# Attention phase: causal masking moved to GpSimd, probability ring enlarged, value product delayed by two pairs, and loads and sums rescheduled

A Trainium2 kernel in raw Bass, reviewed for correctness before it was run.

## The reference

~~~python
import numpy as np
import jax
import jax.numpy as jnp
def _softmax(x, axis=-1):
    return jax.nn.softmax(x, axis=axis)
def _gelu(x):
    return jax.nn.gelu(x, approximate=True)
def _silu(x):
    return jax.nn.silu(x)
def _sigmoid(x):
    return jax.nn.sigmoid(x)
def _layernorm(x, axis=-1, eps=1e-05):
    m = jnp.mean(x, axis=axis, keepdims=True)
    v = jnp.var(x, axis=axis, keepdims=True)
    return (x - m) / jnp.sqrt(v + eps)
def _scatter_add(tgt, idx, src, axis=0):
    return tgt.at[idx].add(src)
def _segment_sum(src, seg, n):
    return jax.ops.segment_sum(src, seg, n)
kernel_name = 'mk_adaln_d1_jaxref_r4_15fa87'
def setup_inputs(seed: int=0):
    np.random.seed(seed)
    _w = jnp.asarray
    def _L0_attn_setup():
        import jax, jax.numpy as jnp
        import numpy as np
        import math
        B, L, D, H = (32, 128, 1024, 32)
        HD = D // H
        key = jax.random.key(seed)
        ks = jax.random.split(key, 9)
        s = 1.0 / math.sqrt(D)
        return {'x': jax.random.normal(ks[0], (B, L, D), jnp.float32), 'Wq': jax.random.normal(ks[1], (D, D), jnp.float32) * s, 'bq': jax.random.normal(ks[2], (D,), jnp.float32) * s, 'Wk': jax.random.normal(ks[3], (D, D), jnp.float32) * s, 'bk': jax.random.normal(ks[4], (D,), jnp.float32) * s, 'Wv': jax.random.normal(ks[5], (D, D), jnp.float32) * s, 'bv': jax.random.normal(ks[6], (D,), jnp.float32) * s, 'Wo': jax.random.normal(ks[7], (D, D), jnp.float32) * s, 'bo': jax.random.normal(ks[8], (D,), jnp.float32) * s}
    _L0_attn_in = _L0_attn_setup()
    def _L0_ffn_setup():
        import jax, jax.numpy as jnp
        import numpy as np
        LORA_SCALE = 16.0 / jnp.sqrt(16.0)
        TOP_K = 2
        key = jax.random.key(seed)
        k1, k2, k3, k4 = jax.random.split(key, 4)
        B_, S, D, O, E, R = (4, 512, 1024, 1024, 4, 16)
        x = jax.random.normal(k1, (B_, S, D), dtype=jnp.float32)
        router_w = jax.random.normal(k2, (E, D), dtype=jnp.float32) * 0.02
        A = jax.random.normal(k3, (E, R, D), dtype=jnp.float32) * 0.02
        B = jax.random.normal(k4, (O,), dtype=jnp.float32)
        B = jax.random.normal(k4, (E, O, R), dtype=jnp.float32) * 0.02
        return {'x': x, 'router_w': router_w, 'A': A, 'B': B}
    _L0_ffn_in = _L0_ffn_setup()
    _L0_c = _w((lambda *s: np.random.randn(*s).astype(np.float32) * 0.05)(4, 1024))
    _L0_wmod = _w((lambda *s: np.random.randn(*s).astype(np.float32) * 0.05)(1024, 6 * 1024) * 1024 ** (-0.5))
    _d = {'L0_attn_x': _L0_attn_in['x'], 'L0_attn_Wq': _L0_attn_in['Wq'], 'L0_attn_bq': _L0_attn_in['bq'], 'L0_attn_Wk': _L0_attn_in['Wk'], 'L0_attn_bk': _L0_attn_in['bk'], 'L0_attn_Wv': _L0_attn_in['Wv'], 'L0_attn_bv': _L0_attn_in['bv'], 'L0_attn_Wo': _L0_attn_in['Wo'], 'L0_attn_bo': _L0_attn_in['bo'], 'L0_ffn_router_w': _L0_ffn_in['router_w'], 'L0_ffn_A': _L0_ffn_in['A'], 'L0_ffn_B': _L0_ffn_in['B'], 'L0_c': _L0_c, 'L0_wmod': _L0_wmod}
    _x0 = _d['L0_attn_x']
    _d['L0_attn_x'] = jax.random.normal(jax.random.fold_in(jax.random.key(seed), 1), (4, 1024, 1024), dtype=_x0.dtype)
    del _x0
    return _d
def reference(L0_attn_x, L0_attn_Wq, L0_attn_bq, L0_attn_Wk, L0_attn_bk, L0_attn_Wv, L0_attn_bv, L0_attn_Wo, L0_attn_bo, L0_ffn_router_w, L0_ffn_A, L0_ffn_B, L0_c, L0_wmod):
    def _L0_attn_ref(x, Wq, bq, Wk, bk, Wv, bv, Wo, bo):
        import jax, jax.numpy as jnp
        import numpy as np
        import math
        B, L, D, H = (32, 128, 1024, 32)
        HD = D // H
        b, l, d = x.shape
        h, hd = (H, HD)
        q = (x @ Wq.T + bq).reshape(b, l, h, hd).transpose(0, 2, 1, 3)
        k = (x @ Wk.T + bk).reshape(b, l, h, hd).transpose(0, 2, 1, 3)
        v = (x @ Wv.T + bv).reshape(b, l, h, hd).transpose(0, 2, 1, 3)
        scores = jnp.einsum('bhqd,bhkd->bhqk', q, k) / math.sqrt(hd)
        causal = jnp.tril(jnp.ones((l, l), bool))
        scores = jnp.where(causal, scores, -jnp.inf)
        att = jax.nn.softmax(scores, axis=-1)
        out = jnp.einsum('bhqk,bhkd->bhqd', att, v)
        out = out.transpose(0, 2, 1, 3).reshape(b, l, d)
        return out @ Wo.T + bo
    def _L0_ffn_ref(x, router_w, A, B):
        import jax, jax.numpy as jnp
        import numpy as np
        LORA_SCALE = 16.0 / jnp.sqrt(16.0)
        TOP_K = 2
        D = x.shape[-1]
        flat = x.reshape(-1, D)
        logits = flat @ router_w.T
        topk_vals, topk_idx = jax.lax.top_k(logits, TOP_K)
        sparse = jnp.full_like(logits, -jnp.inf)
        rows = jnp.arange(logits.shape[0])[:, None]
        sparse = sparse.at[rows, topk_idx].set(topk_vals)
        gates = jax.nn.softmax(sparse, axis=-1)
        mid = jnp.einsum('tf,erf->ter', flat, A)
        all_deltas = jnp.einsum('ter,eor->teo', mid, B) * LORA_SCALE
        delta = jnp.einsum('te,teo->to', gates, all_deltas)
        return delta.reshape(*x.shape[:-1], -1)
    x = L0_attn_x
    mod = (_silu(L0_c) @ L0_wmod).reshape(L0_c.shape[0], 6, 1, -1)
    sa, ca, ga, sb, cb, gb = (mod[:, 0], mod[:, 1], mod[:, 2], mod[:, 3], mod[:, 4], mod[:, 5])
    ga = (2 * (ga >= 0) - 1) * jnp.maximum(jnp.abs(ga), 0.25)
    gb = (2 * (gb >= 0) - 1) * jnp.maximum(jnp.abs(gb), 0.25)
    h = _layernorm(x, axis=-1) * (1 + ca) + sa
    x = x + ga * _L0_attn_ref(h, L0_attn_Wq, L0_attn_bq, L0_attn_Wk, L0_attn_bk, L0_attn_Wv, L0_attn_bv, L0_attn_Wo, L0_attn_bo)
    h = _layernorm(x, axis=-1) * (1 + cb) + sb
    x = x + gb * _L0_ffn_ref(h, L0_ffn_router_w, L0_ffn_A, L0_ffn_B)
    return x
_drawn_inputs = setup_inputs
def setup_inputs(seed=0):
    import zlib
    import numpy as np
    out = dict(_drawn_inputs(seed))
    spreads = {}
    factors = {'L0_attn_bq': 61.738, 'L0_attn_bk': 64.0, 'L0_attn_bv': 6.779, 'L0_attn_bo': 7.477}
    for name, (base, spread) in spreads.items():
        noise = np.random.default_rng([zlib.crc32(name.encode()), seed]).standard_normal(out[name].shape)
        drawn = base * np.exp(spread * noise) if base else spread * noise
        out[name] = jnp.asarray(drawn.astype(out[name].dtype))
    for name, factor in factors.items():
        out[name] = (out[name] * factor).astype(out[name].dtype)
    return out
~~~

## The kernel before

This version passed the check below.

Parts that the change does not touch are left out, as marked.

~~~python
from contextlib import ExitStack
import numpy as np
import concourse.bass as bass
from concourse import mybir
F32 = mybir.dt.float32
F32R = mybir.dt.float32r
BF16 = mybir.dt.bfloat16
ALU = mybir.AluOpType
ACT = mybir.ActivationFunctionType
AX = mybir.AxisListType
P = 128
BANK = 512
HEADS = 32
EPS = 1e-5
LORA_SCALE = 4.0
MASKED = -3.0e38
def wait_apart(eng, sem, value, tally):
    eng.wait_ge(sem, value)
    eng.sem_inc(tally, 1)
class Chain:
    def __init__(self, eng, sem, tally, base=0):
        self.eng, self.sem, self.tally, self.value = eng, sem, tally, base
# ... lines 23 to 26 left out
def adaln_block(nc, x, Wq, bq, Wk, bk, Wv, bv, Wo, bo, router_w, lora_a, lora_b, c, wmod, out):
    NB, L, D = x.shape
    KT = D // P
    TT = L // P
    HD = D // HEADS
    HG = P // HD
    E, R, _ = lora_a.shape
    ER = E * R
    NR = ER + E
    QC = L // BANK
    NG = NB * KT
    SCALE = float(HD) ** -0.5
    QK_ROWS = 3 * HD
    SHIFT_ROW = QK_ROWS
    assert HD == 32 and L == 1024 and D == 1024
    gate_rows = nc.dram_tensor("gate_rows", [NB, 2, D], F32).ap()
    mod_rows = nc.dram_tensor("mod_rows", [NB, 6 * D], F32).ap()
    w_cols = nc.dram_tensor("w_cols", [3, KT, P, D], F32).ap()
    qk_split = nc.dram_tensor("qk_split", [NG, 4, P, L], F32).ap()
    v_tok = nc.dram_tensor("v_tok", [NG, P, TT, P], F32).ap()
    att_raw = nc.dram_tensor("att_raw", [NB, KT, P, L], F32).ap()
    att_sum = nc.dram_tensor("att_sum", [NB, KT, HG, L], F32).ap()
    att_inv = nc.dram_tensor("att_inv", [NB, KT, HG, L], F32).ap()
    with ExitStack() as top:
        def keep(name, shape, dt=F32):
            return top.enter_context(nc.sbuf_tensor(name, shape, dt))
# ... lines 53 to 58 left out
        tally = top.enter_context(nc.semaphore("tally"))
        with ExitStack() as early:
            xn = early.enter_context(nc.sbuf_tensor("xn", [P, TT, D], F32))
            x_loaded = [early.enter_context(nc.semaphore(f"x_loaded{i}")) for i in range(QC)]
# ... lines 63 to 70 left out
def prepare(nc, s):
# ... lines 72 to 74 left out
    MC = 2 * D // BANK
    CB = NB * KT
    MR = 2 * KT * NB
    with ExitStack() as ctx:
        def sb(name, shape, dt=F32):
            return ctx.enter_context(nc.sbuf_tensor(name, shape, dt))
        def sem(name):
            return ctx.enter_context(nc.semaphore(name))
# ... lines 83 to 91 left out
        ps_small = ctx.enter_context(nc.psum_tensor("ps_small", [P, BANK], F32))
        ps_mod = ctx.enter_context(nc.psum_tensor("ps_mod", [P, BANK], F32))
# ... lines 94 to 179 left out
def project(nc, s):
# ... lines 181 to 183 left out
    NH = KT * QC
    UNITS = 3 * QC
    ORDER = (2, 0, 1)
    with ExitStack() as ctx:
        def sb(name, shape, dt=F32):
            return ctx.enter_context(nc.sbuf_tensor(name, shape, dt))
        def sem(name):
            return ctx.enter_context(nc.semaphore(name))
# ... lines 192 to 211 left out
        ps_h = [ctx.enter_context(nc.psum_tensor(f"ps_h{i}", [P, BANK], F32)) for i in range(2)]
        ps_u = [ctx.enter_context(nc.psum_tensor(f"ps_u{i}", [P, BANK], F32)) for i in range(2)]
        ps_v = [ctx.enter_context(nc.psum_tensor(f"ps_v{i}", [P, BANK], F32)) for i in range(QC)]
        ps_w = ctx.enter_context(nc.psum_tensor("ps_w", [P, KT, P], F32))
        weights = [s[("Wq", "Wk", "Wv")[w]] for w in ORDER]
        SEG = BANK // P
# ... lines 218 to 240 left out
        def batches(eng, body):
# ... lines 242 to 244 left out
            body(NB - 1, last=True)
        def groups(eng, body, *cuts):
            for part, (lo, hi) in enumerate(zip((0,) + cuts, cuts + (KT,))):
                if hi - lo == 1:
# ... lines 249 to 253 left out
        def _(sp):
# ... lines 255 to 259 left out
            for m in range(3):
                sp.wait_ge(w_turned, m + 1)
                load_natural(sp, m, 1)
                keep(0, m)
            def batch(b, first=False, last=False):
                if not last:
                    wait_apart(sp, h_turned, NH * (b + 1), tally)
                    load_x(sp, b + 1)
                else:
                    load_mod(sp, 0)
                def group(g, part):
                    n = b * KT + g
                    def refill(m):
# ... lines 273 to 284 left out
                    wait_apart(sp, v_copied, QC * (n + 2), tally)
                    sp.dma_start(v_tok[n], v_out[:]).then_inc(v_stored, 16)
                    refill(0)
                    sp.wait_ge(unit_free, UNITS * n + 4 + 2)
                    sp.dma_start(qk_split[n, 0], qk_hi[:, 0].bitcast(F32)).then_inc(q_stored, 16)
                    sp.dma_start(qk_split[n, 1], qk_lo[:, 0].bitcast(F32)).then_inc(q_stored, 16)
                    refill(1)
                    sp.wait_ge(unit_free, UNITS * n + 6 + 2)
                    sp.dma_start(qk_split[n, 2], qk_hi[:, 1].bitcast(F32)).then_inc(k_stored, 16)
                    sp.dma_start(qk_split[n, 3], qk_lo[:, 1].bitcast(F32)).then_inc(k_stored, 16)
                    refill(2)
                    if last and part < 2:
# ... lines 297 to 311 left out
        @block.gpsimd
        def _(pool):
            nc.gpsimd.memset(minus_half[:], -0.5).then_inc(half_set, 1)
            pool.wait_ge(half_set, 1)
            def rsqrt(tile):
                pool.wait_ge(var_ready, tile + 1)
                nc.gpsimd.tensor_tensor(rstd[:], mean_var[:, 1:2], minus_half[:, 0:1], ALU.pow).then_inc(rstd_ready, 1)
            def batch(b, first=False, last=False):
                for i in range(NH):
                    half, k = divmod(i, KT)
                    pool.wait_ge(h_hi_done, NH * b + i + 1)
                    cols = slice(half * BANK, (half + 1) * BANK)
                    nc.gpsimd.tensor_tensor(h_lo[:, k, cols], h_full[:, i % 3], h_hi[:, k, cols].bitcast(F32), ALU.subtract).then_inc(h_lo_done, 1)
                def group(g, part):
                    if not (last and part == 1):
                        for m in range(3):
# ... lines 328 to 331 left out
            def weights_lo(n, m):
                pool.wait_ge(w_hi_done, 3 * n + m + 1)
                nc.gpsimd.tensor_tensor(w_lo[:, m], w_raw[:, m], w_hi[:, m].bitcast(F32), ALU.subtract).then_inc(w_lo_done, 1)
            half = TT // QC
            for i in range(QC):
                pool.wait_ge(var_ready, (i + 1) * half)
                tiles = slice(i * half, (i + 1) * half)
                nc.gpsimd.tensor_tensor(first_rstd[:, tiles], first_mv[:, tiles, 1], minus_half[:, tiles], ALU.pow).then_inc(rstd_ready, half)
            for m in range(3):
                weights_lo(0, m)
            batches(pool, batch)
        @block.scalar
        def _(act):
# ... lines 345 to 347 left out
            def split_hi(n, g, u):
# ... lines 349 to 352 left out
                bias = bias_col[:, bass.ds(ORDER[m] * KT + g, 1)]
                nc.scalar.activation(qk_hi[:, m - 1, ch * BANK:(ch + 1) * BANK], ps_u[u % 2][:], ACT.Identity, bias=bias, scale=1.0).then_inc(hi_done, 1)
            def copy_v(n, ch):
                act.wait_ge(v_turned, QC * n + ch + 1)
# ... lines 357 to 373 left out
            for m in range(3):
                weights_hi(0, m, True)
            def batch(b, first=False, last=False):
                for i in range(NH):
                    half, k = divmod(i, KT)
                    act.wait_ge(h_full_done, NH * b + i + 1 + 2)
                    nc.scalar.activation(h_hi[:, k, half * BANK:(half + 1) * BANK], h_full[:, i % 3], ACT.Copy).then_inc(h_hi_done, 1)
                def group(g, part):
                    n = b * KT + g
                    copied = first and part == 0
# ... lines 384 to 399 left out
        def _(dve):
# ... lines 401 to 403 left out
            def layernorm(tile, t):
# ... lines 405 to 412 left out
                nc.vector.tensor_scalar(src, src, mean_var[:, 0:1], rstd[:], ALU.subtract, ALU.mult).then_inc(xn_ready, 1)
            def batch(b, first=False, last=False):
                cols = mod1_col[:].rearrange("p (b v k) -> p b v k", b=NB, v=2)
                for i in range(NH):
# ... lines 417 to 419 left out
                    nc.vector.tensor_scalar(h_full[:, i % 3], ps_h[i % 2][:], cols[:, b, 1, k:k + 1], cols[:, b, 0, k:k + 1],
                                            ALU.mult, ALU.add).then_inc(h_full_done, 1)
                with dve.Fori(0, KT) as g:
                    n = b * KT + g
                    for u in range(UNITS):
                        if last and u == UNITS - 1:
                            wait_apart(dve, mod_done, g + 1, tally)
                            for j in range(SEG):
                                part = slice(32 * j, 32 * j + NB)
                                nc.vector.tensor_copy(rows[part, bass.ds(g, 1)], ps_w[part, 0:1]).then_inc(rows_ready, 1)
                        m, ch = divmod(u, QC)
                        bias = bias_col[:, bass.ds(ORDER[m] * KT + g, 1)]
                        if m == 0:
                            dve.wait_ge(unit_done, UNITS * n + u + 1)
                            dve.wait_ge(v_copied, QC * n + ch + 1)
                            nc.vector.tensor_scalar(v_feat[:, ch], ps_u[u % 2][:], bias, None, ALU.add).then_inc(unit_free, 1)
                        else:
                            dve.wait_ge(hi_done, (UNITS - QC) * n + u - QC + 1)
                            part = slice(ch * BANK, (ch + 1) * BANK)
                            nc.vector.scalar_tensor_tensor(qk_lo[:, m - 1, part], ps_u[u % 2][:], bias, qk_hi[:, m - 1, part].bitcast(F32),
                                                           ALU.add, ALU.subtract).then_inc(unit_free, 1)
                    if not last:
                        for i in range(QC):
# ... lines 443 to 462 left out
        def _(pe):
# ... lines 464 to 470 left out
            for m in range(3):
                turn_w(0, m)
            def batch(b, first=False, last=False):
                for i in range(NH):
                    half, k = divmod(i, KT)
# ... lines 476 to 478 left out
                    for t in range(BANK // P):
                        done = nc.tensor.transpose(ps_h[i % 2][:, t * P:(t + 1) * P], xn[:, half * (BANK // P) + t, k * P:(k + 1) * P], ident[:])
                    done.then_inc(h_turned, 1)
                def group(g, part):
                    n = b * KT + g
                    turn = first and part == 0
# ... lines 485 to 509 left out
                    if last:
                        pe.wait_ge(wm_loaded, 16 * (g + 1))
                        wait_apart(pe, rows_ready, SEG * g + SEG, tally)
                        for k in range(KT):
                            for j in range(SEG):
                                done = nc.tensor.matmul(ps_w[32 * j:32 * j + NB, 0], silu_c[:, k], wm[:, k, j * P:(j + 1) * P],
                                                        start=k == 0, stop=k == KT - 1)
                        done.then_inc(mod_done, 1)
                    unit(3)
                    unit(4)
# ... lines 520 to 527 left out
def attend(nc, s):
# ... lines 529 to 531 left out
    SLOTS = 3
    CT = BANK // P
    steps = [(ch, j) for ch in reversed(range(QC)) for j in range((ch + 1) * CT)]
    NSTEP = len(steps)
    PAIRS = NSTEP // 2
    LONG = (QC * CT)
    PBUF = 6
    RB = 3
    ADDS = LONG - 1
    assert QC == 2 and NSTEP % PBUF == 0 and steps[LONG][1] == 0
    def heads_of(i, ch):
        together = 2 if ch == i // CT and i % CT < 2 else 1
        return [tuple(range(h, h + together)) for h in range(0, HG, together)]
    high = [(i, ch, hs) for i in range(CT, TT) for ch in range(QC) for hs in heads_of(i, ch)]
    low = [(i, 0, hs) for i in range(CT) for hs in heads_of(i, 0)]
    EARLY = len(low) // 2
    LAG = 3
    def strewn(t):
        out = [("row", t) + u for u in low[EARLY:]] if t >= 0 else []
        ahead = [("row", t + 1) + u for u in high + low[:EARLY]] if t + 1 < NG else []
        turn_low = [("turn", t, 0)] if t >= 0 else []
        out += ahead[:LAG] + turn_low + ahead[LAG:len(high) + LAG]
        return out + ([("turn", t + 1, 1)] + ahead[len(high) + LAG:] if ahead else [])
    def per_slot(t):
        todo, out = strewn(t), []
        for n in range(2 * NSTEP):
            few = 3 if n in (0, NSTEP) else 2
            out.append(todo[:few])
            todo = todo[few:]
        assert not todo
        return out
    ring = strewn(-1)
    for t in range(NG + 1):
        slots = per_slot(t) if t < NG else [[]] * (2 * NSTEP)
        for n, items in enumerate(slots):
            ring += items
            if n in (3, 7) and t > 0:
                ring.append(("sum", t - 1, 0 if n == 3 else 1))
    place = {use: n for n, use in enumerate(ring)}
    rows_upto, sums_upto = {}, {}
    for use in ring:
        if use[0] == "sum":
            sums_upto[use] = len(sums_upto) + 1
        else:
            rows_upto[use] = len(rows_upto) + 1
    with ExitStack() as ctx:
        def sb(name, shape, dt=F32):
            return ctx.enter_context(nc.sbuf_tensor(name, shape, dt))
        def sem(name):
            return ctx.enter_context(nc.semaphore(name))
# ... lines 582 to 596 left out
        ps_s = [ctx.enter_context(nc.psum_tensor(f"ps_s{i}", [P, 2, BANK], F32)) for i in range(2)]
        ps_r = [ctx.enter_context(nc.psum_tensor(f"ps_r{i}", [P, BANK], F32)) for i in range(RB)]
        ps_o = ctx.enter_context(nc.psum_tensor("ps_o", [P, BANK], F32))
        const_ready, mask_ready, pool_const = sem("const_ready"), sem("mask_ready"), sem("pool_const")
        qkv_loaded = [sem(f"qkv_loaded{i}") for i in range(SLOTS)]
        row_done, row_free, max_ready = sem("row_done"), sem("row_free"), sem("max_ready")
        shift_ready = [sem(f"shift_ready{i}") for i in range(QC)]
        shift_loaded = [sem(f"shift_loaded{i}") for i in range(QC)]
        score_done, exp_done = sem("score_done"), sem("exp_done")
        weighed, o_done, o_copied = sem("weighed"), sem("o_done"), sem("o_copied")
        added_up, sum_done, sum_copied = sem("added_up"), sem("sum_done"), sem("sum_copied")
        att_stored = [sem(f"att_stored{i}") for i in range(QC)]
        sums_stored = [sem(f"sums_stored{i}") for i in range(QC)]
        block = ctx.enter_context(nc.Block())
        def bank_of(use):
            return ps_r[place[use] % RB]
        def offset(k):
            ch, j = steps[k]
            return max(j * P - ch * BANK, 0)
        @block.sync
        def _(sp):
            def load(t):
                slot, done = t % SLOTS, qkv_loaded[t % SLOTS]
                for at, part in ((0, 0), (1, 1), (2, 0)):
                    sp.dma_start(q_st[slot][at * HD:(at + 1) * HD].bitcast(F32), qk_split[t, part].rearrange("(h d) n -> d h n", d=HD)).then_inc(done, 16)
                for at, part in ((0, 2), (1, 2), (2, 3)):
                    sp.dma_start(k_st[slot][at * HD:(at + 1) * HD].bitcast(F32), qk_split[t, part].rearrange("(h d) n -> d h n", d=HD)).then_inc(done, 16)
                sp.dma_start(v_sb[slot][:], v_tok[t]).then_inc(done, 16)
            def load_shift(t, ch):
                sp.wait_ge(shift_ready[ch], t + 1)
                for h in range(HG):
                    dst = q_st[t % SLOTS][SHIFT_ROW:SHIFT_ROW + 1, h, ch * BANK:(ch + 1) * BANK].bitcast(F32)
                    sp.dma_start(dst, shift[ch][h * CT:(h + 1) * CT, :].bitcast(F32)).then_inc(shift_loaded[ch], 16)
            def store_att(t, ch):
                sp.wait_ge(o_copied, 2 * t + 2 - ch)
                sp.dma_start(att_raw[t // KT, t % KT, :, ch * BANK:(ch + 1) * BANK], att[:, ch]).then_inc(att_stored[ch], 16)
            def store_sums(t, ch):
                sp.wait_ge(sum_copied, sums_upto["sum", t, ch])
                sp.dma_start(att_sum[t // KT, t % KT, :, ch * BANK:(ch + 1) * BANK], sums[::HD, ch]).then_inc(sums_stored[ch], 16)
            load(0)
            load(1)
            load_shift(0, 1)
            for t in range(NG):
                if t + 2 < NG:
                    if t > 0:
                        sp.wait_ge(weighed, PAIRS * t)
                    load(t + 2)
                if t > 0:
                    store_att(t - 1, 0)
                    store_sums(t - 1, 0)
                load_shift(t, 0)
                if t > 0:
                    store_sums(t - 1, 1)
                store_att(t, 1)
                if t + 1 < NG:
                    load_shift(t + 1, 1)
            store_att(NG - 1, 0)
            store_sums(NG - 1, 0)
            store_sums(NG - 1, 1)
            for ch in range(QC):
                sp.wait_ge(att_stored[ch], 16 * NG)
                sp.wait_ge(sums_stored[ch], 16 * NG)
        @block.gpsimd
        def _(pool):
            nc.gpsimd.memset(mask_b[:], 0.0).then_inc(pool_const, 1)
            nc.gpsimd.memset(row_mask[:], 0.0).then_inc(pool_const, 1)
            nc.gpsimd.tensor_copy(ident_b[:], ident[:]).then_inc(mask_ready, 1)
            pool.wait_ge(pool_const, 2)
            nc.gpsimd.affine_select(out=mask_b[:], in_=mask_b[:], compare_op=ALU.is_ge, fill=MASKED, base=0,
                                    pattern=[[-1, P]], channel_multiplier=1).then_inc(mask_ready, 1)
            last_block = row_mask[:, BANK - P:BANK]
            nc.gpsimd.affine_select(out=last_block, in_=last_block, compare_op=ALU.is_ge, fill=MASKED, base=0,
                                    pattern=[[-1, P]], channel_multiplier=1).then_inc(mask_ready, 1)
            nc.gpsimd.memset(ones[:], 1.0).then_inc(const_ready, 1)
            pool.wait_ge(mask_ready, 3)
            pool.wait_ge(const_ready, 1)
            for i in range(SLOTS):
                nc.gpsimd.memset(k_st[i][SHIFT_ROW:SHIFT_ROW + 1].bitcast(F32), 1.0).then_inc(const_ready, 1)
            pool.wait_ge(const_ready, SLOTS + 1)
            for t in range(NG):
                total = added[t % 2]
                for k in range(1, LONG):
                    off = offset(k)
                    pool.wait_ge(exp_done, 2 * (NSTEP * t + k + 1))
                    if k == 1:
                        if t > 1:
                            pool.wait_ge(sum_done, sums_upto["sum", t - 2, 1])
                        so_far = prob[:, 0]
                    else:
                        pool.wait_ge(added_up, ADDS * t + k - 1)
                        so_far = total[:, :, off:]
                    nc.gpsimd.tensor_tensor(total[:, :, off:], so_far, prob[:, k % PBUF, :, off:], ALU.add).then_inc(added_up, 1)
        @block.scalar
        def _(act):
            def copy_o(t, ch):
                act.wait_ge(o_done, 2 * t + 2 - ch)
                if t > 0:
                    act.wait_ge(att_stored[ch], 16 * t)
                nc.scalar.activation(att[:, ch], ps_o[:], ACT.Copy).then_inc(o_copied, 1)
            def copy_sums(t, ch):
                act.wait_ge(sum_done, sums_upto["sum", t, ch])
                if t > 0:
                    act.wait_ge(sums_stored[ch], 16 * t)
                nc.scalar.activation(sums[:, ch], bank_of(("sum", t, ch))[:], ACT.Copy).then_inc(sum_copied, 1)
            def exponents(t, k):
                off = offset(k)
                before = NSTEP * t + k - PBUF
                if before >= 0:
                    act.wait_ge(weighed, before // 2 + 1)
                    kb = before % NSTEP
                    if kb < LONG:
                        act.wait_ge(added_up, ADDS * (before // NSTEP) + max(kb, 1))
                    else:
                        act.wait_ge(sum_done, sums_upto["sum", before // NSTEP, 0])
                for pair in range(2):
                    act.wait_ge(score_done, 2 * (NSTEP * t + k) + pair + 1)
                    nc.scalar.activation(prob[:, k % PBUF, 2 * pair:2 * pair + 2, off:], ps_s[pair][:, :, off:], ACT.Exp, scale=SCALE).then_inc(exp_done, 1)
            for t in range(NG):
                for k in range(NSTEP):
                    exponents(t, k)
                    if k == 1 and t > 0:
                        copy_o(t - 1, 0)
                        copy_sums(t - 1, 0)
                    if k == 3 and t > 0:
                        copy_sums(t - 1, 1)
                    if k == LONG + 1:
                        copy_o(t, 1)
            copy_o(NG - 1, 0)
            copy_sums(NG - 1, 0)
            copy_sums(NG - 1, 1)
        @block.vector
        def _(dve):
            def max_row(use):
                _, t, i, ch, hs = use
                width = min(BANK, (i + 1) * P - ch * BANK)
                bank = bank_of(use)
# ... lines 733 to 740 left out
                if ch == i // CT:
                    wait_apart(dve, row_done, rows_upto[use], tally)
                    nc.vector.tensor_tensor_reduce(bank[:, 0:width], bank[:, 0:width], row_mask[:, BANK - width:BANK], 1.0, MASKED,
                                                   ALU.add, ALU.max, dst).then_inc(row_free, 1)
                else:
                    dve.wait_ge(row_done, rows_upto[use])
# ... lines 747 to 751 left out
            def max_shift(use):
                _, t, ch = use
                if t > 0:
                    dve.wait_ge(shift_loaded[ch], 16 * HG * t)
                dve.wait_ge(row_done, rows_upto[use])
                nc.vector.tensor_scalar(shift[ch][:], bank_of(use)[0:HG * CT, 0:P], -1.0, None, ALU.mult).then_inc(row_free, 1)
                dve.wait_ge(row_free, rows_upto[use])
                dve.sem_inc(shift_ready[ch], 1)
# ... lines 760 to 768 left out
        def _(pe):
            pe.wait_ge(mask_ready, 3)
            def bank_free(use):
                if place[use] >= RB:
                    before = ring[place[use] - RB]
                    if before[0] == "sum":
                        pe.wait_ge(sum_copied, sums_upto[before])
                    else:
                        pe.wait_ge(row_free, rows_upto[before])
            def row(use):
                _, t, i, ch, hs = use
# ... lines 780 to 782 left out
                if use[2:] == high[0]:
                    pe.wait_ge(qkv_loaded[t % SLOTS], 16 * 7 * (t // SLOTS + 1))
                bank_free(use)
                for n, h in enumerate(hs):
# ... lines 787 to 792 left out
            def turn_max(use):
# ... lines 794 to 796 left out
                else:
                    pe.wait_ge(row_free, rows_upto["row", t, *low[-1]])
                bank_free(use)
                nc.tensor.transpose(bank_of(use)[0:HG * CT, 0:P], (max_high if ch == 1 else max_low)[:], ident[:]).then_inc(row_done, 1)
            def pass_1(items):
                for use in items:
                    if use[0] == "turn":
                        turn_max(use)
                    else:
                        row(use)
            def scores(t, k, pair):
                ch, j = steps[k]
                off = min(offset(k), BANK - 2 * P)
                on_diagonal = j >= ch * CT
                if 2 * (NSTEP * t + k) > 0:
                    pe.wait_ge(exp_done, 2 * (NSTEP * t + k - 1) + pair + 1)
                for h in range(2):
                    last = nc.tensor.matmul(ps_s[pair][:, h, off:], k_st[t % SLOTS][:, 2 * pair + h, j * P:(j + 1) * P],
                                            q_st[t % SLOTS][:, 2 * pair + h, ch * BANK + off:(ch + 1) * BANK], start=True, stop=not on_diagonal)
                    if on_diagonal:
                        last = nc.tensor.matmul(ps_s[pair][:, h, offset(k):offset(k) + P], mask_b[:], ident_b[:], start=False, stop=True)
                last.then_inc(score_done, 1)
            def weigh(t, p):
                if 2 * p == 0 and t > 0:
                    pe.wait_ge(o_copied, 2 * t)
                if 2 * p == LONG:
                    pe.wait_ge(o_copied, 2 * t + 1)
                pe.wait_ge(exp_done, 2 * (NSTEP * t + 2 * p + 2))
                for k in (2 * p, 2 * p + 1):
                    ch, j = steps[k]
                    off, end = offset(k), j == (ch + 1) * CT - 1
                    for h in range(HG):
                        part = slice(h * HD, (h + 1) * HD)
                        last = nc.tensor.matmul(ps_o[part, off:], v_sb[t % SLOTS][:, j, part], prob[:, k % PBUF, h, off:], start=j == 0, stop=end)
                last.then_inc(weighed, 1)
                if end:
                    pe.wait_ge(weighed, PAIRS * t + p + 1)
                    pe.sem_inc(o_done, 1)
            def sum_low(t):
                use = ("sum", t, 0)
                bank_free(use)
                for k in range(LONG, NSTEP):
                    off = offset(k)
                    for h in range(HG):
                        last = nc.tensor.matmul(bank_of(use)[h * HD:(h + 1) * HD, off:], ones[:], prob[:, k % PBUF, h, off:], start=k == LONG, stop=k == NSTEP - 1)
                last.then_inc(sum_done, 1)
            def sum_high(t):
                use = ("sum", t, 1)
                bank_free(use)
                pe.wait_ge(added_up, ADDS * (t + 1))
                for h in range(HG):
                    last = nc.tensor.matmul(bank_of(use)[h * HD:(h + 1) * HD, :], ones[:], added[t % 2][:, h], start=True, stop=True)
                last.then_inc(sum_done, 1)
            pass_1(strewn(-1))
            pe.wait_ge(const_ready, SLOTS + 1)
            for t in range(NG):
                slots = per_slot(t)
                pe.wait_ge(shift_loaded[1], 16 * HG * (t + 1))
                for p in range(PAIRS):
                    if 2 * p == LONG:
                        pe.wait_ge(shift_loaded[0], 16 * HG * (t + 1))
                    for n in range(4 * p, 4 * p + 4):
                        scores(t, n // 2, n % 2)
                        pass_1(slots[n])
                    if p > 0:
                        weigh(t, p - 1)
                    if p == 0 and t > 0:
                        weigh(t - 1, PAIRS - 1)
                        sum_low(t - 1)
                    if p == 1 and t > 0:
                        sum_high(t - 1)
            weigh(NG - 1, PAIRS - 1)
            sum_low(NG - 1)
            sum_high(NG - 1)
def finish(nc, s):
    tally = s["tally"]
    (x, out, bo, NB, L, D, KT, E, R, ER, NR, ident, down_t, up_t, mod_rows, gate_rows, Wo, att_raw, att_sum, att_inv, HD, HG) = (
        s[n] for n in "x out bo NB L D KT E R ER NR ident down_t up_t mod_rows gate_rows Wo att_raw att_sum att_inv HD HG".split())
    T = 2
    CW = T * P
    CPB = L // CW
    NC = NB * CPB
    HV = D // BANK
    UN = T * HV
    KP = BANK // CW
    TG = KT // KP
    TB = TG - 1
    with ExitStack() as ctx:
        def sb(name, shape, dt=F32):
            return ctx.enter_context(nc.sbuf_tensor(name, shape, dt))
        def sem(name):
            return ctx.enter_context(nc.semaphore(name))
# ... lines 889 to 924 left out
        ps_y2 = ctx.enter_context(nc.psum_tensor("ps_y", [P, 2, BANK], F32))
        ps_t = [ctx.enter_context(nc.psum_tensor(f"ps_t{i}", [P, BANK], F32)) for i in range(TB)]
        ps_l = ctx.enter_context(nc.psum_tensor("ps_l", [P, BANK], F32))
        ps_d2 = ctx.enter_context(nc.psum_tensor("ps_d", [P, 2, BANK], F32))
# ... lines 929 to 949 left out
        block = ctx.enter_context(nc.Block())
        def chunks(eng, body):
            with eng.Fori(0, NB - 1) as b:
                for i in range(CPB):
# ... lines 954 to 959 left out
        def _(sp):
# ... lines 961 to 963 left out
            def load_inv(b, i):
                cols = slice((i % CPB) * CW, (i % CPB + 1) * CW)
                for h in range(HG):
                    src = att_inv[b + i // CPB, :, h, cols].unsqueeze(0).to_broadcast([HD, KT, CW])
                    sp.dma_start(at_inv[h * HD:(h + 1) * HD], src).then_inc(at_loaded, 16)
            def load_at(b, i):
                load_raw(b, i)
# ... lines 971 to 1031 left out
        @block.gpsimd
        def _(pool):
            nc.gpsimd.memset(minus_half[:], -0.5).then_inc(const_ready, 1)
            nc.gpsimd.memset(lower[:], 1.0).then_inc(const_ready, 1)
            pool.wait_ge(const_ready, 2)
            nc.gpsimd.affine_select(out=lower[:], in_=lower[:], compare_op=ALU.is_gt, fill=0.0, base=0,
                                    pattern=[[1, E], [-1, E]], channel_multiplier=0).then_inc(const_ready, 1)
            def split_lo(b, i):
                pool.wait_ge(at_hi_done, b * CPB + i + 1)
                nc.gpsimd.tensor_tensor(at_lo[i % 2][:], at_raw[:], at_hi[i % 2][:].bitcast(F32), ALU.subtract).then_inc(at_lo_done, 1)
            def rsqrt(b, i, a):
                pool.wait_ge(var_ready, T * (b * CPB + i) + a + 1)
                nc.gpsimd.tensor_tensor(rstd[:, a:a + 1], mean_var[:, a, 1:2], minus_half[:], ALU.pow).then_inc(rstd_ready, 1)
            for i in range(2):
                split_lo(0, i)
            for a in range(T):
                rsqrt(0, 0, a)
            def chunk(b, i, last):
# ... lines 1050 to 1052 left out
                for a in range(T):
                    if not (last and i == CPB - 1):
                        rsqrt(b, i + 1, a)
                    pool.wait_ge(d_free, UN * n + HV * (a + 1) + 2)
                    nc.gpsimd.tensor_tensor(delta[:, a], delta[:, a], res[i % 2][:, a], ALU.add).then_inc(out_ready, 1)
            chunks(pool, chunk)
        @block.scalar
        def _(act):
            act.sem_inc(h2_ready, KP)
            cols = mod2_col[:].rearrange("p (b v k) -> p b v k", b=NB, v=2)
            def split_hi(b, i, first=False):
                n = b * CPB + i
                if not first:
# ... lines 1066 to 1074 left out
            def chunk(b, i, last):
                n = b * CPB + i
                for q in range(TG):
# ... lines 1078 to 1080 left out
                    for j in range(KP):
                        k = q * KP + j
                        nc.scalar.activation(h2t[:, k], ps_t[q % TB][:, j * CW:(j + 1) * CW], ACT.Identity,
                                             bias=cols[:, b, 0, k:k + 1], scale=cols[:, b, 1, k:k + 1]).then_inc(h2_ready, 1)
                if not (last and i + 2 >= CPB):
                    split_hi(b, i + 2)
                act.wait_ge(logit_ready, n + 1)
                nc.scalar.activation(expo[:], logit[:], ACT.Exp).then_inc(exp_ready, 1)
            chunks(act, chunk)
        @block.vector
        def _(dve):
# ... lines 1092 to 1096 left out
            def divide(b, i):
                dve.wait_ge(at_loaded, 16 * (1 + HG) * (b * CPB + i + 1))
                nc.vector.tensor_tensor(at_raw[:], at_raw[:], at_inv[:], ALU.mult).then_inc(at_divided, 1)
            def residual(b, i, u, chain):
# ... lines 1101 to 1107 left out
                dve.wait_ge(y_done, UN * n + u + 1)
                nc.vector.tensor_tensor(y, ps_y[u % 2], bo_bc[:, cols], ALU.add).then_inc(y_free, 1)
                wait_apart(dve, y_free, UN * n + u + 1 + 2, tally)
                chain.link(nc.vector.tensor_tensor(y, y, gates_bc[:, 0, bb % 2, cols], ALU.mult))
                if u == 0:
                    dve.wait_ge(res_loaded[i % 2], 16 * (b * (CPB // 2) + i // 2 + 1))
                nc.vector.tensor_tensor(res[i % 2][:, a, cols], res[i % 2][:, a, cols], y, ALU.add).then_inc(x1_ready, 1)
            def layernorm(b, i, a, chain):
                n = b * CPB + i
# ... lines 1117 to 1154 left out
            def modulation():
# ... lines 1156 to 1160 left out
                start.link(nc.vector.tensor_scalar(mag[:], mag[:], 0.25, None, ALU.max))
                nc.vector.scalar_tensor_tensor(gate_in[:], sign[:], -1.0, mag[:], ALU.add, ALU.mult).then_inc(gate_ready, 1)
            dve.wait_ge(sums_loaded, 16)
            nc.vector.reciprocal(inv[:, 0], inv[:, 0]).then_inc(inv_ready, 1)
# ... lines 1165 to 1187 left out
            PRO = UN + 3 * T
            GATES = 11
# ... lines 1190 to 1273 left out
_INS = ["L0_attn_x", "L0_attn_Wq", "L0_attn_bq", "L0_attn_Wk", "L0_attn_bk", "L0_attn_Wv", "L0_attn_bv", "L0_attn_Wo",
        "L0_attn_bo", "L0_ffn_router_w", "L0_ffn_A", "L0_ffn_B", "L0_c", "L0_wmod"]
def kernel(**inputs):
# ... lines 1277 to 1280 left out
    for name in _INS:
        a = np.ascontiguousarray(inputs[name])
        arrays[f"in_{name}"] = a
        args.append(nc.dram_tensor(f"in_{name}", a.shape, mybir.dt.from_np(a.dtype), kind="ExternalInput").ap())
    out = nc.dram_tensor("out_x", arrays["in_L0_attn_x"].shape, F32, kind="ExternalOutput").ap()
# ... lines 1286 to 1289 left out
~~~

## The change

The change takes the diagonal mask matmuls of `scores` off the TensorEngine. `exp` now runs on unmasked scores, and GpSimd zeroes the future entries of each diagonal block in `prob` with `affine_select`. The probability ring grows from 6 to 8 buffers so that `weigh` can trail `scores` by two pairs. The last two partial sums of the long chunk move from GpSimd adds to accumulating matmuls in `sum_high`. Loads of later groups are issued from the scalar queue, and row-max work is spread over five slots per pair.

~~~diff
--- before.py
+++ after.py
@@ -534,40 +534,44 @@
     steps = [(ch, j) for ch in reversed(range(QC)) for j in range((ch + 1) * CT)]
     NSTEP = len(steps)
     PAIRS = NSTEP // 2
     LONG = (QC * CT)
-    PBUF = 6
+    PBUF = 8
     RB = 3
-    ADDS = LONG - 1
-    assert QC == 2 and NSTEP % PBUF == 0 and steps[LONG][1] == 0
+    ADDS = LONG - 3
+    HOPS = 2
+    MASKS = QC * CT
+    FIRST = LONG - CT
+    assert QC == 2 and steps[LONG][1] == 0 and steps[FIRST][1] == CT
     def heads_of(i, ch):
         together = 2 if ch == i // CT and i % CT < 2 else 1
         return [tuple(range(h, h + together)) for h in range(0, HG, together)]
     high = [(i, ch, hs) for i in range(CT, TT) for ch in range(QC) for hs in heads_of(i, ch)]
     low = [(i, 0, hs) for i in range(CT) for hs in heads_of(i, 0)]
-    EARLY = len(low) // 2
+    EARLY = len(low) - HG
     LAG = 3
+    SHARE = (2, 2, 1, 1, 1)
     def strewn(t):
         out = [("row", t) + u for u in low[EARLY:]] if t >= 0 else []
         ahead = [("row", t + 1) + u for u in high + low[:EARLY]] if t + 1 < NG else []
         turn_low = [("turn", t, 0)] if t >= 0 else []
         out += ahead[:LAG] + turn_low + ahead[LAG:len(high) + LAG]
         return out + ([("turn", t + 1, 1)] + ahead[len(high) + LAG:] if ahead else [])
     def per_slot(t):
         todo, out = strewn(t), []
-        for n in range(2 * NSTEP):
-            few = 3 if n in (0, NSTEP) else 2
+        for n in range(PAIRS * len(SHARE)):
+            few = SHARE[n % len(SHARE)]
             out.append(todo[:few])
             todo = todo[few:]
         assert not todo
         return out
     ring = strewn(-1)
     for t in range(NG + 1):
-        slots = per_slot(t) if t < NG else [[]] * (2 * NSTEP)
+        slots = per_slot(t) if t < NG else [[]] * (PAIRS * len(SHARE))
         for n, items in enumerate(slots):
             ring += items
-            if n in (3, 7) and t > 0:
-                ring.append(("sum", t - 1, 0 if n == 3 else 1))
+            if n in (len(SHARE) - 1, 2 * len(SHARE) - 1) and t > 0:
+                ring.append(("sum", t - 1, 1 if n < len(SHARE) else 0))
     place = {use: n for n, use in enumerate(ring)}
     rows_upto, sums_upto = {}, {}
     for use in ring:
         if use[0] == "sum":
@@ -602,27 +606,31 @@
         row_done, row_free, max_ready = sem("row_done"), sem("row_free"), sem("max_ready")
         shift_ready = [sem(f"shift_ready{i}") for i in range(QC)]
         shift_loaded = [sem(f"shift_loaded{i}") for i in range(QC)]
         score_done, exp_done = sem("score_done"), sem("exp_done")
-        weighed, o_done, o_copied = sem("weighed"), sem("o_done"), sem("o_copied")
+        masked, weighed, o_done, o_copied = sem("masked"), sem("weighed"), sem("o_done"), sem("o_copied")
         added_up, sum_done, sum_copied = sem("added_up"), sem("sum_done"), sem("sum_copied")
         att_stored = [sem(f"att_stored{i}") for i in range(QC)]
         sums_stored = [sem(f"sums_stored{i}") for i in range(QC)]
         block = ctx.enter_context(nc.Block())
         def bank_of(use):
             return ps_r[place[use] % RB]
+        def buffer_of(t, k):
+            return (NSTEP * t + k) % PBUF
+        def masked_upto(t, k):
+            return MASKS * t + k - FIRST + 1
         def offset(k):
             ch, j = steps[k]
             return max(j * P - ch * BANK, 0)
+        def load(eng, t):
+            slot, done = t % SLOTS, qkv_loaded[t % SLOTS]
+            for at, part in ((0, 0), (1, 1), (2, 0)):
+                eng.dma_start(q_st[slot][at * HD:(at + 1) * HD].bitcast(F32), qk_split[t, part].rearrange("(h d) n -> d h n", d=HD)).then_inc(done, 16)
+            for at, part in ((0, 2), (1, 2), (2, 3)):
+                eng.dma_start(k_st[slot][at * HD:(at + 1) * HD].bitcast(F32), qk_split[t, part].rearrange("(h d) n -> d h n", d=HD)).then_inc(done, 16)
+            eng.dma_start(v_sb[slot][:], v_tok[t]).then_inc(done, 16)
         @block.sync
         def _(sp):
-            def load(t):
-                slot, done = t % SLOTS, qkv_loaded[t % SLOTS]
-                for at, part in ((0, 0), (1, 1), (2, 0)):
-                    sp.dma_start(q_st[slot][at * HD:(at + 1) * HD].bitcast(F32), qk_split[t, part].rearrange("(h d) n -> d h n", d=HD)).then_inc(done, 16)
-                for at, part in ((0, 2), (1, 2), (2, 3)):
-                    sp.dma_start(k_st[slot][at * HD:(at + 1) * HD].bitcast(F32), qk_split[t, part].rearrange("(h d) n -> d h n", d=HD)).then_inc(done, 16)
-                sp.dma_start(v_sb[slot][:], v_tok[t]).then_inc(done, 16)
             def load_shift(t, ch):
                 sp.wait_ge(shift_ready[ch], t + 1)
                 for h in range(HG):
                     dst = q_st[t % SLOTS][SHIFT_ROW:SHIFT_ROW + 1, h, ch * BANK:(ch + 1) * BANK].bitcast(F32)
@@ -632,28 +640,25 @@
                 sp.dma_start(att_raw[t // KT, t % KT, :, ch * BANK:(ch + 1) * BANK], att[:, ch]).then_inc(att_stored[ch], 16)
             def store_sums(t, ch):
                 sp.wait_ge(sum_copied, sums_upto["sum", t, ch])
                 sp.dma_start(att_sum[t // KT, t % KT, :, ch * BANK:(ch + 1) * BANK], sums[::HD, ch]).then_inc(sums_stored[ch], 16)
-            load(0)
-            load(1)
+            load(sp, 0)
+            load(sp, 1)
             load_shift(0, 1)
             for t in range(NG):
-                if t + 2 < NG:
-                    if t > 0:
-                        sp.wait_ge(weighed, PAIRS * t)
-                    load(t + 2)
                 if t > 0:
-                    store_att(t - 1, 0)
-                    store_sums(t - 1, 0)
+                    store_att(t - 1, 1)
                 load_shift(t, 0)
                 if t > 0:
                     store_sums(t - 1, 1)
-                store_att(t, 1)
+                    store_att(t - 1, 0)
+                    store_sums(t - 1, 0)
                 if t + 1 < NG:
                     load_shift(t + 1, 1)
+            store_att(NG - 1, 1)
+            store_sums(NG - 1, 1)
             store_att(NG - 1, 0)
             store_sums(NG - 1, 0)
-            store_sums(NG - 1, 1)
             for ch in range(QC):
                 sp.wait_ge(att_stored[ch], 16 * NG)
                 sp.wait_ge(sums_stored[ch], 16 * NG)
         @block.gpsimd
@@ -672,21 +677,43 @@
             pool.wait_ge(const_ready, 1)
             for i in range(SLOTS):
                 nc.gpsimd.memset(k_st[i][SHIFT_ROW:SHIFT_ROW + 1].bitcast(F32), 1.0).then_inc(const_ready, 1)
             pool.wait_ge(const_ready, SLOTS + 1)
+            def mask(t, k):
+                ch, j = steps[k]
+                pool.wait_ge(exp_done, 2 * (NSTEP * t + k + 1))
+                off = j * P - ch * BANK
+                own = prob[:, buffer_of(t, k), :, off:off + P]
+                nc.gpsimd.affine_select(out=own, in_=own, compare_op=ALU.is_ge, fill=0.0, base=0,
+                                        pattern=[[0, HG], [1, P]], channel_multiplier=-1).then_inc(masked, 1)
+            def add(t, k):
+                total, off = added[t % 2], offset(k)
+                if k < FIRST:
+                    pool.wait_ge(exp_done, 2 * (NSTEP * t + k + 1))
+                else:
+                    pool.wait_ge(masked, masked_upto(t, k))
+                if k == 1:
+                    if t > 1:
+                        pool.wait_ge(sum_done, sums_upto["sum", t - 2, 1])
+                    so_far = prob[:, buffer_of(t, 0)]
+                else:
+                    pool.wait_ge(added_up, ADDS * t + k - 1)
+                    so_far = total[:, :, off:]
+                nc.gpsimd.tensor_tensor(total[:, :, off:], so_far, prob[:, buffer_of(t, k), :, off:], ALU.add).then_inc(added_up, 1)
             for t in range(NG):
-                total = added[t % 2]
-                for k in range(1, LONG):
-                    off = offset(k)
-                    pool.wait_ge(exp_done, 2 * (NSTEP * t + k + 1))
-                    if k == 1:
-                        if t > 1:
-                            pool.wait_ge(sum_done, sums_upto["sum", t - 2, 1])
-                        so_far = prob[:, 0]
-                    else:
-                        pool.wait_ge(added_up, ADDS * t + k - 1)
-                        so_far = total[:, :, off:]
-                    nc.gpsimd.tensor_tensor(total[:, :, off:], so_far, prob[:, k % PBUF, :, off:], ALU.add).then_inc(added_up, 1)
+                add(t, 1)
+                add(t, 2)
+                mask(t, 4)
+                add(t, 3)
+                mask(t, 5)
+                mask(t, 6)
+                add(t, 4)
+                mask(t, 7)
+                mask(t, 8)
+                add(t, 5)
+                mask(t, 9)
+                mask(t, 10)
+                mask(t, 11)
         @block.scalar
         def _(act):
             def copy_o(t, ch):
                 act.wait_ge(o_done, 2 * t + 2 - ch)
@@ -703,28 +730,34 @@
                 before = NSTEP * t + k - PBUF
                 if before >= 0:
                     act.wait_ge(weighed, before // 2 + 1)
                     kb = before % NSTEP
-                    if kb < LONG:
+                    if kb <= ADDS:
                         act.wait_ge(added_up, ADDS * (before // NSTEP) + max(kb, 1))
                     else:
-                        act.wait_ge(sum_done, sums_upto["sum", before // NSTEP, 0])
+                        act.wait_ge(sum_done, sums_upto["sum", before // NSTEP, kb < LONG])
                 for pair in range(2):
                     act.wait_ge(score_done, 2 * (NSTEP * t + k) + pair + 1)
-                    nc.scalar.activation(prob[:, k % PBUF, 2 * pair:2 * pair + 2, off:], ps_s[pair][:, :, off:], ACT.Exp, scale=SCALE).then_inc(exp_done, 1)
+                    nc.scalar.activation(prob[:, buffer_of(t, k), 2 * pair:2 * pair + 2, off:], ps_s[pair][:, :, off:], ACT.Exp, scale=SCALE).then_inc(exp_done, 1)
             for t in range(NG):
                 for k in range(NSTEP):
                     exponents(t, k)
+                    if k == 0 and t > 0:
+                        copy_o(t - 1, 1)
                     if k == 1 and t > 0:
+                        copy_sums(t - 1, 1)
+                    if k == 3 and t > 0:
                         copy_o(t - 1, 0)
                         copy_sums(t - 1, 0)
-                    if k == 3 and t > 0:
-                        copy_sums(t - 1, 1)
-                    if k == LONG + 1:
-                        copy_o(t, 1)
+                    if k == 4 and 0 < t < NG - 2:
+                        act.wait_ge(weighed, PAIRS * t)
+                        load(act, t + 2)
+                    if k == 0 and t == 0:
+                        load(act, 2)
+            copy_o(NG - 1, 1)
+            copy_sums(NG - 1, 1)
             copy_o(NG - 1, 0)
             copy_sums(NG - 1, 0)
-            copy_sums(NG - 1, 1)
         @block.vector
         def _(dve):
             def max_row(use):
                 _, t, i, ch, hs = use
@@ -806,29 +839,29 @@
                         row(use)
             def scores(t, k, pair):
                 ch, j = steps[k]
                 off = min(offset(k), BANK - 2 * P)
-                on_diagonal = j >= ch * CT
                 if 2 * (NSTEP * t + k) > 0:
                     pe.wait_ge(exp_done, 2 * (NSTEP * t + k - 1) + pair + 1)
                 for h in range(2):
                     last = nc.tensor.matmul(ps_s[pair][:, h, off:], k_st[t % SLOTS][:, 2 * pair + h, j * P:(j + 1) * P],
-                                            q_st[t % SLOTS][:, 2 * pair + h, ch * BANK + off:(ch + 1) * BANK], start=True, stop=not on_diagonal)
-                    if on_diagonal:
-                        last = nc.tensor.matmul(ps_s[pair][:, h, offset(k):offset(k) + P], mask_b[:], ident_b[:], start=False, stop=True)
+                                            q_st[t % SLOTS][:, 2 * pair + h, ch * BANK + off:(ch + 1) * BANK], start=True, stop=True)
                 last.then_inc(score_done, 1)
             def weigh(t, p):
                 if 2 * p == 0 and t > 0:
                     pe.wait_ge(o_copied, 2 * t)
                 if 2 * p == LONG:
                     pe.wait_ge(o_copied, 2 * t + 1)
-                pe.wait_ge(exp_done, 2 * (NSTEP * t + 2 * p + 2))
+                if 2 * p < FIRST:
+                    pe.wait_ge(exp_done, 2 * (NSTEP * t + 2 * p + 2))
+                else:
+                    pe.wait_ge(masked, masked_upto(t, 2 * p + 1))
                 for k in (2 * p, 2 * p + 1):
                     ch, j = steps[k]
                     off, end = offset(k), j == (ch + 1) * CT - 1
                     for h in range(HG):
                         part = slice(h * HD, (h + 1) * HD)
-                        last = nc.tensor.matmul(ps_o[part, off:], v_sb[t % SLOTS][:, j, part], prob[:, k % PBUF, h, off:], start=j == 0, stop=end)
+                        last = nc.tensor.matmul(ps_o[part, off:], v_sb[t % SLOTS][:, j, part], prob[:, buffer_of(t, k), h, off:], start=j == 0, stop=end)
                 last.then_inc(weighed, 1)
                 if end:
                     pe.wait_ge(weighed, PAIRS * t + p + 1)
                     pe.sem_inc(o_done, 1)
@@ -837,38 +870,41 @@
                 bank_free(use)
                 for k in range(LONG, NSTEP):
                     off = offset(k)
                     for h in range(HG):
-                        last = nc.tensor.matmul(bank_of(use)[h * HD:(h + 1) * HD, off:], ones[:], prob[:, k % PBUF, h, off:], start=k == LONG, stop=k == NSTEP - 1)
+                        last = nc.tensor.matmul(bank_of(use)[h * HD:(h + 1) * HD, off:], ones[:], prob[:, buffer_of(t, k), h, off:], start=k == LONG, stop=k == NSTEP - 1)
                 last.then_inc(sum_done, 1)
             def sum_high(t):
                 use = ("sum", t, 1)
                 bank_free(use)
                 pe.wait_ge(added_up, ADDS * (t + 1))
                 for h in range(HG):
-                    last = nc.tensor.matmul(bank_of(use)[h * HD:(h + 1) * HD, :], ones[:], added[t % 2][:, h], start=True, stop=True)
+                    nc.tensor.matmul(bank_of(use)[h * HD:(h + 1) * HD, :], ones[:], added[t % 2][:, h], start=True, stop=False)
+                for k in range(ADDS + 1, LONG):
+                    off = offset(k)
+                    for h in range(HG):
+                        last = nc.tensor.matmul(bank_of(use)[h * HD:(h + 1) * HD, off:], ones[:], prob[:, buffer_of(t, k), h, off:], start=False, stop=k == LONG - 1)
                 last.then_inc(sum_done, 1)
             pass_1(strewn(-1))
             pe.wait_ge(const_ready, SLOTS + 1)
             for t in range(NG):
                 slots = per_slot(t)
-                pe.wait_ge(shift_loaded[1], 16 * HG * (t + 1))
                 for p in range(PAIRS):
-                    if 2 * p == LONG:
-                        pe.wait_ge(shift_loaded[0], 16 * HG * (t + 1))
-                    for n in range(4 * p, 4 * p + 4):
-                        scores(t, n // 2, n % 2)
-                        pass_1(slots[n])
-                    if p > 0:
-                        weigh(t, p - 1)
-                    if p == 0 and t > 0:
-                        weigh(t - 1, PAIRS - 1)
-                        sum_low(t - 1)
-                    if p == 1 and t > 0:
-                        sum_high(t - 1)
-            weigh(NG - 1, PAIRS - 1)
-            sum_low(NG - 1)
-            sum_high(NG - 1)
+                    turns = slots[p * len(SHARE):(p + 1) * len(SHARE)]
+                    for n in range(4):
+                        pass_1(turns[n])
+                        if n == 0 and 2 * p in (0, LONG):
+                            pe.wait_ge(shift_loaded[steps[2 * p][0]], 16 * HG * (t + 1))
+                        scores(t, 2 * p + n // 2, n % 2)
+                    pass_1(turns[4])
+                    if p >= HOPS:
+                        weigh(t, p - HOPS)
+                    elif t > 0:
+                        weigh(t - 1, PAIRS - HOPS + p)
+                        (sum_high if p == 0 else sum_low)(t - 1)
+            for p in range(PAIRS - HOPS, PAIRS):
+                weigh(NG - 1, p)
+                (sum_low if p == PAIRS - 1 else sum_high)(NG - 1)
 def finish(nc, s):
     tally = s["tally"]
     (x, out, bo, NB, L, D, KT, E, R, ER, NR, ident, down_t, up_t, mod_rows, gate_rows, Wo, att_raw, att_sum, att_inv, HD, HG) = (
         s[n] for n in "x out bo NB L D KT E R ER NR ident down_t up_t mod_rows gate_rows Wo att_raw att_sum att_inv HD HG".split())
~~~

## The check

The check is the build for the chip, then a run in the instruction-level simulator with its race detector on. The run must end, and the outputs must be finite and agree with the reference within bounds. The ways it can end:

A. it passes
B. a data race: two accesses to the same memory (SBUF, PSUM or DRAM) that nothing orders, a PSUM bank conflict among them
C. a semaphore race: a wait that different increments can meet, or an increment or clear that is not ordered with a wait and can change what the wait sees
D. deadlock or hang: instructions wait on each other for ever, whether the build finds the cycle, the simulator stops, or the run times out
E. NaN or inf turns up in an output or on the way
F. wrong values: finite, but they differ from the reference by more than the check allows
G. a read of memory that was never written or still holds another tile's data, or an access out of bounds
H. the build refuses the kernel: no space, an operand or instruction that the hardware rules do not allow, or a check of the builder such as low-precision accumulation
I. the chip stops the program with an error

## The review, before the run

Constants: NG=32, NSTEP=12, PAIRS=6, LONG=8, FIRST=4, ADDS=5, MASKS=8, PBUF=8, RB=3. Both halves of the new assert hold: `steps[8]=(0,0)` and `steps[4]=(1,4)`.

**Row schedule.** `high` has 28 entries, `low` has 12, and EARLY is 8. `strewn(t)` gives 4+36+1+1 = 42 items. `per_slot` takes 6·(2+2+1+1+1) = 42, so `assert not todo` holds exactly. The ring inserts sum(t-1,1) after slot 4 and sum(t-1,0) after slot 9. PE calls `sum_high` after `turns[4]` of p=0 and `sum_low` after `turns[4]` of p=1, so the orders agree, tail included. `("sum", tb, kb < LONG)` uses a bool key, which equals 0 or 1. Turn (t,0) still precedes every low row of t+1, so `max_low` is safe.

**`prob` reuse.** `exponents(t,k)` overwrites the buffer of global step 12t+k-8.
- kb 0..5: waits for `weighed` and `added_up >= 5*tb+max(kb,1)`, which cover the readers.
- kb 6,7: waits for `weighed` and for `sum_high`, which now reads them directly.
- kb 8..11: waits for `weighed` and `sum_low`.

The tightest case is `exponents(t,2)`, which needs `sum_high(t-1)`. PE issues that at p=0, before `scores(t,2)`, so there is no cycle. `exponents(t,4)` needs `sum_low(t-1)` from p=1, also before its own scores.

**`masked`.** Pool issues masks 4,5,6,7,8,9,10,11 in order, 8 per group. `masked_upto(t,11)=8t+8`, which matches. `weigh(t,2)` needs 8t+2 and `weigh(t,5)` needs 8t+8. `add(t,4)` and `add(t,5)` wait on `masked`, which supplies the Pool-to-Pool wait that the Trainium skill's GPSIMD page asks for. `sum_high` and `sum_low` follow in PE order the `weigh` that waited for their masks. Pool's mask 8 before add 5 needs `exp(t,8)`, whose `prob` reuse waits ask only for `weigh(t,0)` and add 1. No cycle.

**Mask geometry.** `pattern=[[0, HG], [1, P]]` with multiplier -1 keeps query >= key, with keys on partitions. It agrees with the removed mask product. Future scores can exceed the causal maximum, but the gap after scaling is a few tens at most, well below fp32 `exp` overflow. The select replaces those values with 0.

**`ps_o`.** Copies run (t-1,1) at k=0 and (t-1,0) at k=3. `weigh(t-1,4)` waits for 2t-1 and `weigh(t,0)` waits for 2t. `o_done` and `o_copied` count in the same order.

**`sum_high` accumulation.** `start=True` covers all 512 columns of each 32-partition quadrant. The later `start=False` writes at 256 and 384 then add. Per the skill's PSUM page, starts in different quadrants do not disturb each other.

**Loads.** t=0 loads group 2, and t=1..29 load groups 3..31. `act.wait_ge(weighed, PAIRS * t)` protects the slot of t-1, as before. The SP and ACT increments of `qkv_loaded` are separated by that wait. Each slot has one load in flight, 112 counts each.

**SP order.** Each store or shift load waits on work that does not depend on a later SP instruction. `load_shift(t+1,1)` comes after the k=3 copies, and PE needs it only at the next p=0.

**Space, the least trusted place.** Two more `prob` buffers cost 16 KiB per partition if they are fp32. Estimate: q and k 96 KiB, v 12, prob 64, added 16, att and sums 8, row mask 2, small tiles about 2, kept tensors about 7. That is about 207 KiB against the roughly 208 KiB usable on the skill's SBUF page. It appears to fit, narrowly, though the declarations are left out. PSUM stays at 4+3+1 = 8 banks.

Chances: A 75%, B 4%, C 3%, D 4%, E 2%, F 2%, G 1%, H 8%, I 1%.

Forecast: A

## The result

The version passed the check. It also gave the right result on a Trainium2 chip.

## Which parts matter

Each of these was run through the same check:

- the change without its part at lines 676 to 726 (from `for t in range(NG):`) of the kernel before: deadlocked ("DeadlockException: Deadlock detected! / simulate(): machine quiescent with 43 timeline(s) still parked — deadlock: /   core 0 I-10832: parked on DeviceAcquire { device: Engine { engine: PE, component: WAIT_STAGE }, role: OTHER, parts: DeviceParts { mask: 65535, mode: 0 } }")
- the change without its part at lines 830 to 870 (from `last = nc.tensor.matmul(ps_o[part, off:], v_sb[t % SLOTS][:, j, part],`) of the kernel before: deadlocked ("DeadlockException: Deadlock detected! / simulate(): machine quiescent with 11 timeline(s) still parked — deadlock: /   core 0 I-11419: parked on SemWait { wait: SyncWait { sync_type: semaphore, id: 175, ant_name: Some("o_copied"), wait_mode: sem_ge_imm, wait_value: Some(1), wait_reg: None }, receive_overhead_ns: 12 }")

## Why

The version passed the check and gave the right result on a Trainium2 chip. The two reduced runs show that the engine programs depend on each other. The remaining points rest on reading the code.

**`ps_o` hand-over (consistent with a run).**
- ACT now runs `copy_o(t - 1, 1)` after `exponents(t, 0)`, and that copy gives `weigh(t-1, 4)` its `o_copied`.
- PE at p = 0 issues the scores of steps 0 and 1 of group t, and only then `weigh(t - 1, PAIRS - HOPS + p)`, which is `weigh(t-1, 4)`. The scores that ACT needs are therefore already queued ahead of the wait.
- In the run with the old PE loop, PE's order is the scores of group 0, then `weigh(0, 4)` at p = 5, then `scores(1, 0, 0)`. ACT's order is the exponents of group 0, then `exponents(1, 0)`, then `copy_o(0, 1)`.
- There `weigh(0, 4)` waits for `o_copied` 1. ACT cannot reach that copy, because `exponents(1, 0)` waits for scores that stand behind `weigh(0, 4)`. The tool names `o_copied` with wait value 1. SP's `store_att(0, 1)` asks for the same value, but by the code SP stands earlier, at `load_shift(1, 1)`: the old loop ends at slot 23 of the 30, and the turn (1, 1) lies in slot 25. That gap would have stopped this run at group 1 in any case, so the run does not isolate the hand-over.

**`masked` (consistent with a run).**
- `weigh` waits on `masked_upto(t, 2 * p + 1)`, and Pool issues eight masks per group in rising order. Group t therefore ends at 8t + 8, which is what `weigh(t, 5)` asks for.
- With the old Pool and ACT code, PE's order at p = 4 of group 0 is the scores of steps 8 and 9, then `weigh(0, 2)`, then the scores of step 10. `weigh(0, 2)` waits for `masked` 2, and no instruction increments `masked`.
- The printed line names only a PE WAIT_STAGE, so the semaphore is inferred.

**The `prob` ring.**
- NSTEP is 12 and PBUF is 8, so the buffer depends on the group: (1, 0) lies in buffer 4, where `k % PBUF` says 0. Every writer and reader shown uses `buffer_of`.
- One index left as `k % PBUF` would agree throughout the even groups and go wrong in the odd ones, first in group 1 (not run). Both reduced runs mix the two forms, but by the counts above they stop in group 0, so they do not test this.

**Depth and `sum_high`.**
- `sum_high` now reads steps 6 and 7 from `prob`, so ACT waits on `sums_upto["sum", before // NSTEP, kb < LONG]`. With eight buffers, `exponents(t, 2)` is the first to need `sum_high(t-1)`, which PE issues at p = 0, ahead of `scores(t, 2)`.
- With PBUF at 6, PE's order would be `scores(t, 0)`, `scores(t, 1)`, `sum_high(t-1)`, and `exponents(t, 0)` would already need that sum. `scores(t, 1)` would wait for `exponents(t, 0)`, which would wait for the sum behind it. That is a deadlock (not run).
- Five adds cover steps 0 to 5, and `range(ADDS + 1, LONG)` gives 6 and 7. The first matmul of each head has `start=True` over all 512 columns, and the later ones add from column 256 on and from column 384 on.

**Mask values.** `affine_select` replaces future entries with 0.0 instead of scaling them, and each consumer of a diagonal step is behind `masked`. The finite outputs show that the unmasked `exp` did no harm on these inputs.

**Loads.** ACT's `load(act, t + 2)` waits on `weighed` 6t, which covers the last reader of the slot of group t-1. SP loads 0 and 1, and ACT loads 2 to 31, so each group is loaded once.

**Not settled.** The runs do not show how much SBUF remains, how far the future scores stay from overflow on other inputs, or which waits are redundant. Several ACT waits on `weighed` and `sum_done` may already be implied by `score_done` and PE order.

## On a chip

For this version the stated chip run gave the right result, which closes the question of values for that run. Nothing shown says how often it was run or how fast it is. For Pool, the Trainium skill's GPSIMD page says consecutive instructions do not synchronise the cores; the code's waits on `masked` and `added_up` order `mask` and `add`.

## The review in hindsight

The forecast was right. The deciding step was placing each ACT wait against the PE call that meets it, for example "PE issues that at p=0, before `scores(t,2)`, so there is no cycle."

Some steps were weaker. The `ps_o` paragraph gives the places of the copies and the wait values and says that `o_done` and `o_copied` "count in the same order", but it does not place the waits in PE's order. That does not exclude a deadlock: in the run with the old PE loop the o_copied counts still matched the waits, and it stopped on `o_copied`. What closes it for `weigh(t-1, 4)` is the place of `weigh(t - 1, PAIRS - HOPS + p)` after the scores of steps 0 and 1. The review made SBUF space its least trusted place, and the build accepted the space.

The review also says `masked` supplies the wait "that the Trainium skill's GPSIMD page asks for". That page speaks of partitions written by a different core, whereas `mask` and `add` work on the same partitions. The wait is sound, but that page's warning does not cover this case; nothing shown says that the wait could be dropped. The gap of "a few tens at most" before `exp` was stated without working.

## What to carry to other kernels

When work is delayed by some trips on one engine, list both engines' programs in order and check that what the other engine needs stands ahead of each wait. Matching counts are not enough, as the stop on `o_copied` shows. When a change adds a semaphore that another engine waits on, confirm that its increments exist for every trip and add up to the last wait.
